# A change to a kernel

A Trainium2 kernel in Tile. Each change is traced through the code before it is run; then its result is given, and at the end why.

## The inputs

From the reference program:

~~~python
kernel_name = 'mk_gps_d1_gnn_r16_1fc262'
~~~

The reference program's inputs, by name, type and shape:

~~~text
x: float32 [3125, 256]
src: int32 [100000]
dst: int32 [100000]
L0_gnn_theta_w: float32 [256, 256]
L0_gnn_theta_b: float32 [256]
L0_gnn_phi_w: float32 [256, 256]
L0_gnn_phi_b: float32 [256]
L0_mix_w_qkv: float32 [1536, 256]
L0_mix_w_out: float32 [256, 512]
L0_mix_b_out: float32 [256]
L0_ffn_Wr: float32 [256, 8]
L0_ffn_br: float32 [8]
L0_ffn_ln_g: float32 [8, 256]
L0_ffn_ln_b: float32 [8, 256]
L0_ffn_W1: float32 [8, 256, 1024]
L0_ffn_b1: float32 [8, 1024]
L0_ffn_W2: float32 [8, 1024, 256]
L0_ffn_b2: float32 [8, 256]
~~~

## The kernel

This version passes the check below. Parts that the changes do not touch are left out, as marked.

~~~python
from contextlib import ExitStack
import concourse.bass as bass
import concourse.tile as tile
from concourse import mybir
from concourse._compat import with_exitstack
from concourse.masks import make_identity
F32 = mybir.dt.float32
BF16 = mybir.dt.bfloat16
I32 = mybir.dt.int32
I16 = mybir.dt.int16
U32 = mybir.dt.uint32
AF = mybir.ActivationFunctionType
OP = mybir.AluOpType
AX = mybir.AxisListType
PSUM = bass.MemoryType.PSUM
DRAM = bass.MemoryType.DRAM
P = 128
N = 3125
NT = 25
NP = NT * P
TAIL = N - (NT - 1) * P
D = 256
NE = 100000
T = 782
EP = P * T
HEADS, DH = 8, 64
INNER = HEADS * DH
E = 8
H = 1024
FC = H // P
DENSE = (5, 6, 7, 0, 1, 2, 3, 4)
# ... lines 32 to 50 stand in the diff
KR = EP // KEYS
DUMP = NP
MAGIC = 1597463007.0
@with_exitstack
def gps_layer(ctx: ExitStack, tc: tile.TileContext, x, src, dst, thetaT, phiT, gbias, wq, wkvT,
              woT, bout, wr, br, small, w12, b2, out):
    nc = tc.nc
    keep = ctx.enter_context(tc.tile_pool(name="keep", bufs=1))
    dram = ctx.enter_context(tc.tile_pool(name="dram", bufs=1, space=DRAM))
    clock = {"now": 0.0, "edges": 0, "tasks": 0, "pe": 0.0}
    def on_pe(us):
        clock["pe"] = max(clock["pe"], clock["now"]) + us / TICK
# ... lines 63 to 74 left out
    def move(queue, to, of):
        now = queue.dma_start(to, of)
        if moved:
            tc.add_manual_dep(now.ins, moved[-1].ins.name, mybir.DependencyInfo(
                mybir.DependencyClass.NoSync, mybir.DependencyReason.DATA), reason="issue order")
        moved[:] = [now]
# ... lines 81 to 85 left out
        for table, index, of in rows:
# ... lines 87 to 90 left out
    b_d = dram.tile([NP, D], F32, name="b_d")
# ... lines 92 to 95 left out
    ident = keep.tile([P, P], F32, name="ident")
    make_identity(nc, ident)
# ... lines 98 to 103 stand in the diff
    nc.gpsimd.iota(apart, pattern=[[1, P]], base=0, channel_multiplier=-1, allow_small_or_imprecise_dtypes=True)
    before = keep.tile([P, P], F32, name="before")
    nc.vector.tensor_scalar(before, apart, 0.0, None, op0=OP.is_gt)
# ... lines 107 to 112 left out
    following = to_next(ea, apart)
    one_less = ea.tile([P, P], F32, name="one_less")
    nc.vector.tensor_scalar(one_less, apart, 1.0, None, op0=OP.is_equal)
# ... lines 116 to 120 left out
    nc.gpsimd.iota(count, pattern=[[1, E]], base=0, channel_multiplier=0, allow_small_or_imprecise_dtypes=True)
# ... lines 122 to 124 left out
    nc.gpsimd.iota(node, pattern=[[P, NT]], base=0, channel_multiplier=1, allow_small_or_imprecise_dtypes=True)
    lane = node[:, 0:1]
# ... lines 127 to 129 left out
    nc.vector.tensor_scalar(real, lane, float(TAIL), None, op0=OP.is_lt)
# ... lines 131 to 134 left out
    SPLIT = GROUPS[0][0]
    xn_lo = keep.tile([P, SPLIT, D], F32, name="xn_lo")
    xn_hi = keep.tile([P, NT - SPLIT, D], F32, name="xn_hi")
# ... lines 138 to 140 left out
        rows = xn2(i).rearrange("p (c k) -> p c k", c=2)
# ... lines 142 to 147 left out
    wr_sb = keep.tile([P, 2, E], F32, name="wr_sb")
    br_sb = keep.tile([1, E], F32, name="br_sb")
# ... lines 150 to 163 stand in the diff
        return of[P * COL[g]:P * (COL[g] + n)].rearrange("(p t) -> p t", t=n)
    x_rows = x[0:(NT - 1) * P].rearrange("(i p) d -> p i d", p=P)
    def load_x():
        nc.vector.memset(x_sb[:, NT - 1, :], 0.0)
        for i0 in range(0, NT - 1, 6):
# ... lines 169 to 177 left out
        nc.vector.tensor_scalar(to, of, mean, rs, op0=OP.subtract, op1=OP.mult)
    def norm_stages(work, ps, i, wb=None, b_rows=None, held=None):
# ... lines 180 to 186 left out
        tr = ps.tile([P, 2, P], F32, name="tr")
# ... lines 188 to 202 left out
    def skewed(pieces, stages):
        pieces = list(pieces)
        for k in range(len(pieces) + max(ago for _, ago in stages)):
# ... lines 206 to 212 stand in the diff
            for k in range(2):
# ... lines 214 to 224 stand in the diff
        run = pool.tile([P, NT], F32, name="run")
        nc.vector.tensor_reduce(run, past_p, AX.X, OP.add)
        keys = {}
        def fetch():
# ... lines 229 to 245 stand in the diff
        nc.tensor.matmul(next_p, following[1], upto[:, 1:NT + 1], start=False, stop=True)
        yield 2
        has = pool.tile([P, NT], F32, name="has")
        nc.vector.tensor_tensor(has, upto[:, 0:NT], next_p, OP.is_gt)
        nc.vector.tensor_tensor(has, has, upto[:, 0:NT], OP.mult)
        for (i0, i1), most in bound:
            nc.vector.scalar_tensor_tensor(end_i[:, i0:i1], has[:, i0:i1], float(most), has[:, i0:i1], op0=OP.is_le,
                                           op1=OP.mult)
# ... lines 254 to 261 left out
        next_p = ps.tile([P, n], F32, name="mm")
# ... lines 263 to 272 left out
        nc.vector.tensor_scalar(dump, lane, float(DUMP), None, op0=OP.add)
# ... lines 274 to 279 left out
        rows = pool.tile([P, 2, P], F32, name="rows")
        for g in range(n):
            rows_p = ps.tile([P, 2, P], F32, name="mm")
# ... lines 283 to 289 left out
            rows = pool.tile([P, 2, P], F32, name="rows")
# ... lines 291 to 303 left out
        lt_p = ps.tile([P, 2, P], F32, name="mm")
# ... lines 305 to 314 left out
        cr_p = ps.tile([P, D], F32, name="mm")
# ... lines 316 to 324 left out
        r1 = work.tile([P, D], F32, name="r1", bufs=4)
# ... lines 326 to 328 left out
        am = ps.tile([P, 2 * D], F32, name="mm")
# ... lines 330 to 341 left out
        for _ in range(3):
# ... lines 343 to 347 left out
    def token_tile(work, ps, i, r1, slices, carried, top, top_i, newton=False, then=None,
# ... lines 349 to 353 left out
        for g in slices:
            picks.append(work.tile([P, P], F32, name="oh", bufs=G))
            nc.vector.tensor_scalar(picks[-1], apart, to_node[:, g, i:i + 1], None, op0=OP.is_equal)
        yield after(3)
        if also is not None:
# ... lines 359 to 365 stand in the diff
                yield 1
            nc.tensor.matmul(r2, picks[k], carried[g], start=(k == 0), stop=(k == len(slices) - 1))
# ... lines 368 to 374 left out
        nc.vector.scalar_tensor_tensor(xi, r1, 0.0, xi, op0=OP.max, op1=OP.add)
# ... lines 376 to 400 left out
        tr = ps.tile([P, 2, P], F32, name="mm")
# ... lines 402 to 408 left out
        lg = ps.tile([P, E], F32, name="mm")
# ... lines 410 to 416 left out
    def shares(ro, i0, i1, top, top_i, made, wait=0):
# ... lines 418 to 435 left out
    def slots(ro, ps, g, half, i0, i1, pick, taken, chosen=None):
        first, cap = GROUPS[g][0], CAPS[g]
# ... lines 438 to 443 left out
        cnt_p = ps.tile([P, 2, nt, E], F32, name="mm")
# ... lines 445 to 473 left out
        base = ro.tile([P, E], F32, name="base")
        nc.vector.tensor_scalar(base, count, float(cap), None, op0=OP.mult)
# ... lines 476 to 496 left out
    HALF = FC * D
    def first_of(w):
# ... lines 499 to 506 stand in the diff
            for k in range(0, 2 * HALF, HALF // 2):
                part = slice(k, k + HALF // 2)
                parts.append(lambda part=part: move(queue, w[:, part], w12[e, :, part]))
        return first_of(w[:, 0:HALF]), second_of(w[:, HALF:2 * HALF])
# ... lines 511 to 516 stand in the diff
            for f in range(FC):
# ... lines 518 to 524 stand in the diff
                if f in between:
                    between[f]()
                yield
            self.second(FC)
            self.behind = [hT, w2t, done, {}, parts, part]
# ... lines 530 to 540 left out
                    yp[r] = self.ps.tile([P, D], F32, name="yp")
# ... lines 542 to 550 left out
    class Stream:
        def __init__(self, wts, act, ps):
            self.wts, self.act, self.ps = wts, act, ps
            self.lots, self.through, self.open = [], set(), True
            self.held = {}
            self.parts = []
# ... lines 557 to 572 stand in the diff
            if 2 * v < len(self.lots) and ("xs", v) not in self.held and not self.on_chip(2 * v):
                xs = self.held["xs", v] = self.at(v % 2)
# ... lines 575 to 584 left out
        def turn(self, u):
            if ("hot", u) in self.held and ("tr", u) not in self.held:
                tr = self.held["tr", u] = self.ps.tile([P, 2, ROWS], F32, name="trf", bufs=1)
                i0, i1 = GROUPS[G - 2]
                hot = self.held["hot", u]
                for c in range(2):
# ... lines 591 to 597 stand in the diff
                tr = self.held["tr", u] = self.ps.tile([P, 2, ROWS], F32, name="trf", bufs=1)
                n = self.half(u)
# ... lines 600 to 605 left out
        def scaled(self, u):
            if ("tr", u) in self.held and ("xe", u) not in self.held:
# ... lines 608 to 628 stand in the diff
                        yield room()
                    units.behind = None
# ... lines 631 to 646 left out
                if u % 2 == 0:
                    ys = self.at(2) if v % 2 else self.act.tile([P, 4, D], F32, name="ys", bufs=1)
                def done(r, yp, u=u, ys=ys):
# ... lines 650 to 657 stand in the diff
                between = {4: lambda: self.turn(u + 1), 6: lambda: self.scaled(u + 1)}
# ... lines 659 to 662 left out
                if h == 0:
                    q += 1
                    if q:
                        between[7] = lambda: (self.next_w(q + 2, self.parts), self.part())
                at_step = dict(between)
# ... lines 668 to 674 stand in the diff
                dense_w[DENSE[k]] = self.held["w", q - 2 + k]
            dense_half(0, 1, xn_hi[:, 0:FC, :].rearrange("p i d -> p (i d)"), nc.scalar)
            clock["through"] = True
    def spread(pool, i, pick):
        by = pool.tile([P, 2, E], F32, name="by", bufs=1)
# ... lines 680 to 682 left out
    def dense_tile(act, ps, mm, i, shared, w, next_w, order=range(E), ready=None):
        tr = mm.tile([P, 2, P], F32, name="mm")
# ... lines 685 to 688 left out
        held = {}
# ... lines 690 to 693 left out
                held["xe", e] = act.tile([P, 2, ROWS], F32, name="xe")
                for c in range(2):
                    nc.vector.tensor_scalar(held["xe", e][:, c, 0:P], xT[:, c, :], sm[:, c, e:e + 1],
                                            sm[:, 2 + c, e:e + 1], op0=OP.mult, op1=OP.add)
# ... lines 698 to 702 left out
            bt_p = mm.tile([E, P], F32, name="mm")
# ... lines 704 to 708 left out
            bb = mm.tile([P, D], F32, name="mm")
            nc.tensor.matmul(bb, held["bt"], b2_sb, start=True, stop=True)
            nc.vector.tensor_add(x_sb[:, i, :], x_sb[:, i, :], bb)
        units = Units(ps, act, True)
# ... lines 713 to 728 left out
        for _ in units.last():
# ... lines 730 to 733 left out
        for _ in steps:
# ... lines 735 to 737 left out
    by_hand.enter_context(tc.manual_schedule(engines={ET.PE, ET.DVE, ET.Activation, ET.SP}))
    first = ExitStack()
    work = first.enter_context(tc.tile_pool(name="first", bufs=3))
# ... lines 741 to 750 stand in the diff
        of_slice = slice(COL[g], COL[g + 1] if g < G else T)
        move(nc.sync, srcI[:, of_slice], rows_of(src, g))
        move(nc.sync, dstI[:, of_slice], rows_of(dst, g))
    run_keys()
    b_rows = b_d.rearrange("(i p) d -> p i d", p=P)
    b_held = {}
    skewed((norm_stages(work, ps1, i, wb, b_rows, b_held) for i in range(NT)), ((4, 5), (3, 4), (2, 3), (1, 2), (0, 0)))
    first.close()
    ea = early.enter_context(tc.tile_pool(name="early2", bufs=1))
    wkv = ea.tile([P, 2, 2 * INNER], F32, name="wkv")
# ... lines 761 to 769 stand in the diff
        am_b = ea.tile([1, 3 * D], F32, name="am_b")
        move(nc.scalar, am_b[:, 0:D], bout)
# ... lines 772 to 776 left out
        low = ea.tile([1, D], F32, name="low")
        nc.vector.memset(low, NEG)
        zero = ea.tile([P, 1, D], F32, name="zero")
        nc.vector.memset(zero, 0.0)
# ... lines 781 to 788 stand in the diff
        move(nc.scalar, kept[:, STEPS[G - 1] - KEPT:STEPS[G - 1], :], zero.to_broadcast([P, KEPT, D]))
        for g, cap in enumerate(CAPS):
# ... lines 791 to 798 left out
    def order():
# ... lines 800 to 810 left out
        prev_p = mm.tile([P, n], F32, name="mm")
# ... lines 812 to 828 left out
        all_p = mm.tile([P, 1], F32, name="mm")
        nc.tensor.matmul(all_p, ones, bad[:, 0:1], start=True, stop=True)
        yield 2
        nc.vector.tensor_scalar(ok, all_p, 0.0, None, op0=OP.is_equal)
        yield 1
# ... lines 834 to 873 stand in the diff
        wkv_h = wkv.rearrange("p c (h e) -> p (c h) e", e=DH)
        nc.vector.tensor_reduce(wm, wkv_h, AX.X, OP.add)
        nc.vector.tensor_scalar(wm, wm, 1.0 / DH, None, op0=OP.mult)
        nc.vector.tensor_tensor(wkv_h, wkv_h, wm[:, :, None].to_broadcast([P, 4 * HEADS, DH]), OP.subtract)
    def mixer(i):
        kv = p2.tile([P, 2, INNER], F32, name="kv")
        for k in range(2):
# ... lines 881 to 898 stand in the diff
        kn = mixp.tile([P, HEADS, DH], F32, name="kn")
        nc.vector.tensor_tensor(kn, kv[:, 0, :].rearrange("p (h e) -> p h e", e=DH),
# ... lines 901 to 903 left out
        for r in range(4):
# ... lines 905 to 918 stand in the diff
            yield 2
            nc.scalar.copy(gs[:, r, :], gp)
        for c in range(2):
            mp = mm.tile([P, D], F32, name="mm")
# ... lines 923 to 927 left out
    def start(task, at=None):
        clock["tasks"] += 1
        tasks.append([clock["now"] if at is None else at, clock["tasks"], task])
    def tick():
        while True:
# ... lines 933 to 938 left out
            if wait is None:
# ... lines 940 to 944 left out
    at_hand = {}
# ... lines 946 to 956 stand in the diff
            return (at_hand["amp"] if name == "am" else mm).tile(shape, dt, name=name)
    both_ps = Both()
    carried = {}
    routed = set()
    def routed_tile(i, *args, **also):
        yield from token_tile(at_hand["tok"], both_ps, i, *args, **also)
        routed.add(i)
    def dispatch(g, half, i0, i1, top, top_i, taken):
# ... lines 965 to 971 stand in the diff
                      15 if g == G - 2 and half == 0 else 0)
        start(rest, clock["now"] + next(rest))
        if g == G - 2:
            yield from slots(ro, mm, g, half, i0, i1, made[0], taken, at_hand["ffn"].chosen)
            return
        yield from slots(ro, mm, g, half, i0, i1, made[0], taken)
        yield 9
        put = []
        for i in range(i0, i1):
            n = rows_in(i)
            for k in range(2):
                put.append((xs_d[g][:], slot_i[0:n, k, i:i + 1], xn2(i)[0:n]))
        scatter(*put)
    def group(g):
        i0, i1 = GROUPS[g]
        ro = at_hand["route"]
        top = ro.tile([P, i1 - i0, E], F32, name="top")
        top_i = ro.tile([P, i1 - i0, E], U32, name="top_i")
# ... lines 990 to 996 stand in the diff
        if g == G - 1:
# ... lines 998 to 1000 left out
            start(routed_tile(0, last_rows(at_hand["tok"], 0, rows), slices, carried, top[:, 0, :], top_i[:, 0, :],
                              newton=True, then=lambda: start(dense), also=ends, at_once=1))
# ... lines 1003 to 1008 left out
            clock["shared"] = True
# ... lines 1010 to 1016 stand in the diff
            start(routed_tile(i, last_rows(at_hand["tok"], i, rows), slices, carried, top[:, i - i0, :],
# ... lines 1018 to 1021 left out
        while any(t[2] is one for t in tasks for one in waiting):
            yield 1
# ... lines 1024 to 1034 stand in the diff
        nc.tensor.matmul(sum_p, ones[:, 0:1], bad, start=True, stop=True)
        yield 4
# ... lines 1037 to 1043 left out
    dense_w = {}
    def dense_half(e, k, to, queue=nc.sync):
        move(queue, to, w12[e, :, k * HALF:(k + 1) * HALF])
        dense_w.setdefault(e, {})[k] = (first_of, second_of)[k](to)
# ... lines 1048 to 1095 stand in the diff
        end_f = tok.tile([P, 1], F32, name="end_f", bufs=1)
        nc.vector.tensor_copy(end_f, end_i[:, 0:1])
        run_at = tok.tile([P, 1], F32, name="run_at", bufs=1)
        nc.vector.tensor_scalar(run_at, lane, float(STEPS[g]), None, op0=OP.mult)
        yield 2
        row_p = mm.tile([P, P], F32, name="mm")
        nc.tensor.transpose(row_p, end_f.to_broadcast([P, P]), ident)
        on_pe(0.3)
        yield 3
        row = tok.tile([P, P], F32, name="end_row", bufs=1)
        nc.vector.tensor_scalar(row, row_p, run_at, None, op0=OP.subtract)
        for j in range(KEPT):
            nc.vector.tensor_scalar(end_ones(j), row, float(1 + P * COL[g] + STEPS[g] - KEPT + j), None, op0=OP.is_equal)
            yield 1
        yield 2
        here_p = mm.tile([P, 1], F32, name="mm")
        for j in range(KEPT):
            nc.tensor.matmul(here_p, end_ones(j), ones[:, 0:1], start=(j == 0), stop=(j == KEPT - 1))
        on_pe(1.2)
        yield 3
        none = tok.tile([P, 1], F32, name="none_here", bufs=1)
        nc.vector.tensor_scalar(none, here_p, -1.0, -NEG, op0=OP.add, op1=OP.mult)
        nc.vector.scalar_tensor_tensor(end_i[:, 0:1], here_p, 0.0, end_f, op0=OP.is_equal, op1=OP.mult)
        ends["none"] = none
# ... lines 1120 to 1126 left out
            ends["rows"] = at_hand["tok"].tile([P, D], F32, name="kept", bufs=1)
# ... lines 1128 to 1131 left out
        rows = [y[:, k * (W // 2):k * (W // 2) + nt, :] for k in range(2)]
# ... lines 1133 to 1148 left out
        i0, i1 = GROUPS[g]
# ... lines 1150 to 1169 left out
        most = STEPS[g] - KEPT
        n = -(-most // W)
        at = [most * k // n for k in range(n + 1)] + [most + 4, STEPS[g]]
# ... lines 1173 to 1175 left out
    def folding():
        for g in range(G):
            last = None
            rows = s_d[1 + P * COL[g]:1 + P * COL[g + 1], :].rearrange("(p t) d -> p t d", t=STEPS[g])
            for w, (t0, n) in enumerate(starts(g)):
                for j in range(n):
                    while clock["edges"] < min(COL[g] + t0 + j + LAG, COL[G]):
                        yield 1
                    last = fold(wins[g, w], j, COL[g] + t0 + j, last)
                    if g == G - 1 and t0 + j >= STEPS[g] - KEPT:
                        start(pick_ends(t0 + j - STEPS[g] + KEPT, last), clock["now"] + 0.5)
                if g < G - 1 or t0 + n < STEPS[g]:
# ... lines 1188 to 1193 stand in the diff
    start(folding())
# ... lines 1195 to 1203 stand in the diff
        yield 12
        yield from mixer_product()
        yield 2
# ... lines 1207 to 1212 stand in the diff
            wins[g, w] = wide.tile([P, W, D], F32, name="g")
            for j in range(n):
# ... lines 1215 to 1229 left out
    with tc.If(wrong > 0), tc.tile_pool(name="general", bufs=1) as ge:
        flat_d = dram.tile([EP], I32, name="flat_d")
        dstI = ge.tile([P, T], I32, name="dstI")
        with tc.tile_pool(name="sort", bufs=1) as so, tc.tile_pool(name="sort_w", bufs=2) as sw, \
                tc.tile_pool(name="sort_p", bufs=1, space=PSUM) as ps:
            LOW = 64
# ... lines 1236 to 1267 left out
                base = sw.tile([P, LOW], F32, name="base")
# ... lines 1269 to 1277 left out
                    run_ = sw.tile([P, T], F32, name="run")
# ... lines 1279 to 1288 left out
            nc.sync.dma_start(flat_d.rearrange("(p t) -> p t", p=P), dstI)
        load_x()
# ... lines 1291 to 1297 stand in the diff
            yes = ag.tile([P, 1], F32, name="yes")
            nc.vector.memset(yes, 1.0)
# ... lines 1300 to 1316 left out
        with tc.tile_pool(name="all", bufs=2) as al, tc.tile_pool(name="all_w", bufs=2) as aw, \
                tc.tile_pool(name="all_p", bufs=2, space=PSUM) as ps, \
                tc.tile_pool(name="all_mm", bufs=1, space=PSUM) as pm:
            for i in range(NT):
                top = al.tile([P, 1, E], F32, name="top")
                top_i = al.tile([P, 1, E], U32, name="top_i")
                all_of(token_tile(al, pm, i, last_rows(al, i, s_d[:]), (0,), carried, top[:, 0, :], top_i[:, 0, :]))
                made = []
                all_of(shares(al, i, i + 1, top, top_i, made))
# ... lines 1326 to 1332 stand in the diff
                all_of(dense_tile(al, ps, pm, i, made, w, next_w))
def kernel(x, src, dst, L0_gnn_theta_w, L0_gnn_theta_b, L0_gnn_phi_w, L0_gnn_phi_b, L0_mix_w_qkv,
# ... lines 1335 to 1364 left out
    args = [nc.dram_tensor(k, v.shape, mybir.dt.from_np(v.dtype), kind="ExternalInput").ap()
            for k, v in arrays.items()]
    args.append(nc.dram_tensor("out", (N, D), F32, kind="ExternalOutput").ap())
# ... lines 1368 to 1370 left out
~~~

## The check

Each version is built for the chip and then run in the instruction-level simulator with its race detector on. The run must end, and the outputs must be finite and agree with the reference within bounds. A version can fail by a data race, a semaphore race, a deadlock, NaN or inf, wrong values, a read of memory that it has not written, or a refusal by the build. The simulator fills memory that was never written with NaN and refuses most reads of bytes that still belong to an earlier tile. Tile gives a tile its slot at its first write; tiles of one tag take their slots in the order in which the code first writes them, while other ready work may be reordered; a deadlock over slots is found when the kernel is built.

## Change 1, to the kernel above

~~~diff
--- before.py
+++ after.py
@@ -32,19 +32,23 @@
 SM = 4 + FC
 EPS = 1e-5
 NEG = -1.0e38
-GROUPS = ((12, 25), (5, 12), (1, 5), (0, 1))
-STEPS = (240, 195, 194, 126)
-CAPS = (512, 256, 176)
-LOT = (256, 256, 176)
+GROUPS = ((11, 25), (4, 11), (1, 4), (0, 1))
+STEPS = (263, 209, 157, 98)
+CAPS = (512, 256, 128)
+LOT = (256, 256, 128)
+PARTS = (2, 2, 1)
 G = len(GROUPS)
 COL = [sum(STEPS[:g]) for g in range(G + 1)]
-FIRST = 4
+FIRST = 16
+CHUNK = 4
+PIECES = ((0, 12), (12, 25))
 REST = T - COL[G]
 W = 8
 WN = 5
 KEPT = 6
-LAG, STORED, PER_MIX = 6, 4, 6
+LAG, STORED, PER_MIX = 6, 4, 5
 PER_TILE = (5, 7, 4)
+PACE = (4.5, 3.5, 176)
 TICK = 1.25
 ROWS = 256
 KEYS = 391
@@ -98,6 +102,18 @@
     win = ExitStack()
     wide = win.enter_context(tc.tile_pool(name="win", bufs=WN))
     mm = win.enter_context(tc.tile_pool(name="mm", bufs=2, space=PSUM))
+    shared_by = win.enter_context(tc.tile_pool(name="shared_by", bufs=1))
+    big = shared_by.tile([P, 2, 4 * H], F32, name="big")
+    ring = shared_by.tile([P, 14, ROWS], F32, name="ring")
+    flat = big.rearrange("p k n -> p (k n)")
+    KEY_HOME = 20
+    bT = flat[:, 0:2 * NP].rearrange("p (h n) -> p h n", h=2)
+    of_ring = ring.rearrange("p k n -> p (k n)")
+    LONG = 13 * P // 2
+    masks = [flat[:, 2 * NP + k * LONG:2 * NP + (k + 1) * LONG].bitcast(BF16) for k in range(2)]
+    halves = [of_ring[:, k * NP // 2:(k + 1) * NP // 2] for k in range(2)]
+    no_edge = halves[1][0:FIRST].bitcast(BF16)
+    unread = halves[0][:, 0:LONG].bitcast(BF16)
     early = ExitStack()
     ea = early.enter_context(tc.tile_pool(name="early", bufs=1))
     apart = keep.tile([P, P], F32, name="apart")
@@ -150,14 +166,17 @@
     b2_sb = keep.tile([E, D], F32, name="b2_sb")
     sm = keep.tile([P, SM, E], F32, name="sm")
     table = keep.tile([P, 1], F32, name="table")
-    no_edge = keep.tile([P, FIRST, NT], F32, name="no_edge")
+    most = keep.tile([P, 2, 2, FIRST], F32, name="most")
+    of_first = keep.tile([FIRST, D], F32, name="of_first")
+    row_of = keep.tile([FIRST, FIRST], BF16, name="row_of")
     bad = keep.tile([P, 2 * G - 1], F32, name="bad")
     share = keep.tile([P, 2, NT], F32, name="share")
     slot_i = keep.tile([P, 2, NT], I32, name="slot_i")
     from_i = keep.tile([P, 2, NT], I32, name="from_i")
     full = keep.tile([P, E], F32, name="full")
     place = keep.tile([P, CAPS[G - 2]], I16, name="place")
-    nc.gpsimd.iota(place, pattern=[[1, 2], [2, CAPS[G - 2] // 2]], base=1, channel_multiplier=0)
+    nc.gpsimd.iota(place, pattern=[[1, CAPS[G - 2]]], base=1, channel_multiplier=0)
+    nc.vector.tensor_copy(row_of, ident[0:FIRST, 0:FIRST])
     nc.vector.memset(bad, 0.0)
     def rows_of(of, g):
         n = STEPS[g] if g < G else REST
@@ -206,7 +225,7 @@
             for stage, ago in stages:
                 if 0 <= k - ago < len(pieces):
                     next(pieces[k - ago], None)
-    def search(pool, work, ps, flat):
+    def search(pool, work, ps, flat, home, scratch=None):
         table = flat.rearrange("(r t) -> r t", t=KEYS)
         ends = work.tile([P, 2], I32, name="ends")
         with nc.allow_non_contiguous_dma(reason="one edge of each run"):
@@ -214,11 +233,11 @@
                 move(nc.sync, ends[:, k:k + 1], table[k * P:(k + 1) * P, KEYS - 1:KEYS])
         ends_f = work.tile([P, 2], F32, name="ends_f")
         nc.vector.tensor_copy(ends_f, ends)
-        row = work.tile([P, NP], I16, name="row")
+        row = scratch[0] if scratch else work.tile([P, NP], I16, name="row")
         nc.gpsimd.iota(row, pattern=[[1, NP]], base=0, channel_multiplier=0)
         past_p = ps.tile([P, NT, 2], F32, name="past_p")
         for k in range(2):
-            past = work.tile([P, NP], BF16, name="past")
+            past = scratch[1] if scratch else work.tile([P, NP], BF16, name="past")
             nc.vector.tensor_scalar(past, row, ends_f[:, k:k + 1], None, op0=OP.is_le)
             for i in range(NT):
                 nc.tensor.matmul(past_p[:, i, k:k + 1], past[:, i * P:(i + 1) * P], one_h, start=True, stop=True)
@@ -229,17 +248,17 @@
             run_i = pool.tile([P, NT], I32, name="run_i")
             nc.vector.tensor_copy(run_i, run)
             for i in reversed(range(NT)):
-                keys[i] = pool.tile([P, KEYS], I32, name=f"keys{i}")
+                keys[i] = home(i)
                 gather(keys[i], table, run_i[:, i:i + 1])
         return run, keys, fetch
-    def places(pool, ps, run, keys, bound, following):
+    def places(pool, ps, run, keys, bound, following, pause=2):
         upto = pool.tile([P, NT + 1], F32, name="upto")
         nc.vector.memset(upto[:, NT:NT + 1], 0.0)
         for i in reversed(range(NT)):
             hit = pool.tile([P, KEYS], BF16, name="hit", bufs=2)
             nc.vector.tensor_scalar(hit, keys[i], node[:, i:i + 1], 0.0, op0=OP.is_ge, op1=OP.add,
                                     accum_out=upto[:, i:i + 1])
-            yield 2
+            yield pause
         nc.vector.scalar_tensor_tensor(upto[:, 0:NT], run, float(KEYS), upto[:, 0:NT], op0=OP.mult, op1=OP.add)
         next_p = ps.tile([P, NT], F32, name="mm")
         nc.tensor.matmul(next_p, following[0], upto[:, 0:NT], start=True, stop=False)
@@ -359,7 +378,7 @@
             while "rows" not in also:
                 yield 0.5
             nc.vector.tensor_max(r1, r1, also["rows"])
-            nc.vector.tensor_max(r1[0:FIRST, :], r1[0:FIRST, :], also["first"])
+            nc.vector.tensor_max(r1[0:FIRST, :], r1[0:FIRST, :], of_first)
         r2 = ps.tile([P, D + 1], F32, name="am")
         for k, g in enumerate(slices):
             while g not in carried:
@@ -499,8 +518,7 @@
         return w.rearrange("p (c f k) -> p c f k", c=2, f=FC)
     def second_of(w):
         return w.rearrange("p (f d) -> p f d", f=FC)
-    def load_w(pool, e, queue, parts=None):
-        w = pool.tile([P, 2 * HALF], F32, name="w")
+    def load_w(w, e, queue, parts=None):
         if parts is None:
             move(queue, w, w12[e])
         else:
@@ -511,6 +529,11 @@
     class Units:
         def __init__(self, ps, act, whole=False):
             self.ps, self.act, self.behind, self.whole = ps, act, None, whole
+        def hidden(self):
+            if self.act is not at_hand.get("act"):
+                return self.act.tile([P, ROWS], F32, name="hT", bufs=14)
+            clock["hidden"] = (clock.get("hidden", -1) + 1) % 14
+            return ring[:, clock["hidden"], :]
         def run(self, e, w1t, xe, w2t, done, between, parts, part):
             n = parts * part
             hT = []
@@ -518,7 +541,7 @@
                 hp = self.ps.tile([P, ROWS], F32, name="hp")
                 for c in range(2):
                     nc.tensor.matmul(hp[:, 0:n], w1t[:, c, f, :], xe[:, c, 0:n], start=(c == 0), stop=(c == 1))
-                hT.append(self.act.tile([P, ROWS], F32, name="hT", bufs=14))
+                hT.append(self.hidden())
                 nc.scalar.activation(hT[f][:, 0:n], hp[:, 0:n], AF.Gelu, bias=sm[:, 4 + f, e:e + 1])
                 on_pe(n / P * 0.43)
                 self.second(f)
@@ -557,16 +580,18 @@
         def add(self, g):
             self.lots += [(g, e, h) for e in range(E) for h in range(CAPS[g] // LOT[g])]
         def half(self, u):
-            return LOT[self.lots[u][0]] // 2
+            g = self.lots[u][0]
+            return LOT[g] // PARTS[g]
         def two(self, what, v):
             g, e, h = self.lots[2 * v]
             rows = what[g][e * CAPS[g]:e * CAPS[g] + 2 * LOT[g]]
-            return rows.rearrange("(k p s) d -> p k s d", p=LOT[g] // 2, k=2 * LOT[g] // CAPS[g])
+            return rows.rearrange("(k p s) d -> p k s d", p=self.half(2 * v), k=2 * LOT[g] // CAPS[g])
         def at(self, to):
             return xn_hi[:, 4 * to:4 * to + 4, :]
         def as_two(self, rows, v):
             g = self.lots[2 * v][0]
-            return rows[0:LOT[g] // 2].rearrange("p (k s) d -> p k s d", k=2 * LOT[g] // CAPS[g])
+            of = rows[0:self.half(2 * v), 0:2 * PARTS[g], :]
+            return of.rearrange("p (k s) d -> p k s d", k=2 * LOT[g] // CAPS[g])
         def on_chip(self, u):
             return u < len(self.lots) and self.lots[u][0] == G - 2
         def rows(self, v):
@@ -591,7 +616,7 @@
                     for i in range(i0, i1):
                         nc.tensor.matmul(tr[:, c, 0:CAPS[G - 2]], xn2(i)[:, c * P:(c + 1) * P], hot[:, i - i0, :],
                                          start=(i == i0), stop=(i == i1 - 1))
-                on_pe(2.4)
+                on_pe(1.5)
                 if u + 1 == len(self.lots):
                     dense_half(0, 0, xn_lo[:, 1:1 + FC, :].rearrange("p i d -> p (i d)"), nc.scalar)
             elif ("xs", u // 2) in self.held and ("tr", u) not in self.held:
@@ -608,21 +633,27 @@
                 e = self.lots[u][1]
                 xe = self.held["xe", u] = self.act.tile([P, 2, ROWS], F32, name="xe")
                 for c in range(2):
-                    n = 2 * self.half(u)
+                    n = LOT[self.lots[u][0]]
                     nc.scalar.activation(xe[:, c, 0:n], self.held["tr", u][:, c, 0:n], AF.Identity,
                                          bias=sm[:, 2 + c, e:e + 1], scale=sm[:, c, e:e + 1])
         def next_w(self, q, parts=None):
             if q < (G - 1) * E:
-                self.held["w", q] = load_w(self.wts, q % E, nc.scalar, parts)
+                self.held["w", q] = load_w(self.wts[q % 3], q % E, nc.scalar, parts)
         def part(self):
             if self.parts:
                 self.parts.pop(0)()
+        def more_w(self):
+            while "firsts" not in clock:
+                yield 1
+            for k in range(1, 3):
+                self.next_w(k)
+                yield 25
         def go(self):
             units = Units(self.ps, self.act)
             u, q = 0, -1
-            for k in range(3):
-                self.next_w(k)
-                yield 25
+            self.next_w(0)
+            start(self.more_w())
+            yield 25
             while True:
                 if u == len(self.lots):
                     for _ in units.last():
@@ -650,8 +681,8 @@
                     g, e, h = self.lots[u]
                     n = self.half(u)
                     nc.tensor.matmul(yp[0:n, :], ident[0:E, e:e + 1].to_broadcast([E, n]), b2_sb, start=False, stop=True)
-                    nc.scalar.copy(ys[0:n, u % 2 * 2 + r, :], yp[0:n, :])
-                    if u % 2 and r:
+                    nc.scalar.copy(ys[0:n, u % 2 * PARTS[g] + r, :], yp[0:n, :])
+                    if u % 2 and r == PARTS[g] - 1:
                         move(nc.scalar, self.two(ys_d, u // 2), self.as_two(ys, u // 2))
                         if u + 1 == len(self.lots) or self.lots[u + 1][0] != g:
                             self.through.add(g)
@@ -668,7 +699,7 @@
                 for f in (0, 2, 5):
                     between[f] = lambda f=f: (self.part(), at_step.get(f, int)())
                 w1t, w2t = self.held["w", q]
-                for _ in units.run(e, w1t, self.held["xe", u], w2t, done, between, 2, self.half(u)):
+                for _ in units.run(e, w1t, self.held["xe", u], w2t, done, between, PARTS[g], self.half(u)):
                     yield room()
                 u += 1
             for k in range(3):
@@ -741,10 +772,15 @@
     once = first.enter_context(tc.tile_pool(name="once", bufs=1))
     ps1 = first.enter_context(tc.tile_pool(name="first_p", bufs=2, space=PSUM))
     ps0 = first.enter_context(tc.tile_pool(name="past_p", bufs=1, space=PSUM))
-    wb = once.tile([P, 2, D], F32, name="wb")
+    wb = ea.tile([P, 2, D], F32, name="wb")
     move(nc.scalar, am_w[:, :, 0:D], thetaT.rearrange("(c p) o -> p c o", p=P))
     move(nc.scalar, wb, phiT.rearrange("(c p) o -> p c o", p=P))
-    run, keys, run_keys = search(ea, once, ps0, dst)
+    more_keys = wide.tile([P, W, D], F32, name="g").rearrange("p j d -> p (j d)").bitcast(I32)
+    held_keys = flat.bitcast(I32)
+    def key_home(i):
+        of, at = (held_keys, i) if i < KEY_HOME else (more_keys, i - KEY_HOME)
+        return of[:, at * KEYS:(at + 1) * KEYS]
+    run, keys, run_keys = search(ea, once, ps0, dst, key_home, (halves[0].bitcast(I16), halves[1].bitcast(BF16)))
     load_x()
     nc.vector.tensor_sub(wb, wb, am_w[:, :, 0:D])
     for g in range(G + 1):
@@ -761,9 +797,10 @@
     move(nc.scalar, wkv, wkvT.rearrange("(c p) e -> p c e", p=P))
     mixp = early.enter_context(tc.tile_pool(name="mix", bufs=2))
     p1 = early.enter_context(tc.tile_pool(name="p1", bufs=1, space=PSUM))
+    p3 = early.enter_context(tc.tile_pool(name="p3", bufs=1, space=PSUM))
     p2 = early.enter_context(tc.tile_pool(name="p2", bufs=2, space=PSUM))
-    wq_sb = ea.tile([P, INNER // P, D], F32, name="wq_sb")
-    wo_sb = ea.tile([P, INNER // P, D], F32, name="wo_sb")
+    column = ea.tile([P, FIRST * NT], I16, name="column")
+    nc.gpsimd.iota(column, pattern=[[1, FIRST * NT]], base=0, channel_multiplier=0)
     ok = ea.tile([P, 1], F32, name="ok")
     cuts(dstI, 0, STEPS[0])
     def loads():
@@ -781,8 +818,6 @@
         yield 20
         nc.vector.tensor_add(bias[:, 0:D], am_b[:, D:2 * D], am_b[:, 2 * D:3 * D])
         nc.vector.tensor_copy(bias[:, D:2 * D], am_b[:, 0:D])
-        move(nc.scalar, wq_sb, wq.rearrange("(r p) d -> p r d", p=P))
-        move(nc.scalar, wo_sb, woT.rearrange("(r p) o -> p r o", p=P))
         yield 10
         move(nc.scalar, s_d[0:1, :], low)
         kept = s_d[1 + P * COL[G - 1]:1 + P * COL[G], :].rearrange("(p t) d -> p t d", t=STEPS[G - 1])
@@ -834,40 +869,100 @@
         firsts = [dstI[:, COL[g]:COL[g] + 1] for g in range(G)]
         lasts = [dstI[:, COL[g + 1] - 1:COL[g + 1]] for g in range(G)]
         yield from borders(ea, mm, firsts, lasts, ok, following)
-        yield 4
-        yield from first_nodes()
-        yield 80
-        yield from places(ea, mm, run, keys, [(GROUPS[g], P * COL[g + 1]) for g in range(G)], following)
+    def one_bank():
+        if "ffp" in at_hand:
+            return at_hand["ffp"].tile([P, 2, ROWS], F32, name="trf", bufs=1).rearrange("p c n -> p (c n)")
+        return p3.tile([P, 2 * ROWS], F32, name="bank")
     def first_nodes():
         part = ea.tile([P, REST], I32, name="part")
         nc.vector.tensor_scalar(part, srcI[:, COL[G]:T], P - 1, None, op0=OP.bitwise_and)
         low = ea.tile([P, REST], F32, name="of_lane")
-        nc.vector.tensor_scalar(low, part, lane, None, op0=OP.subtract)
+        nc.vector.tensor_copy(low, part)
         part = ea.tile([P, REST], I32, name="part")
         nc.vector.tensor_scalar(part, srcI[:, COL[G]:T], 7, None, op0=OP.logical_shift_right)
         high = ea.tile([P, REST], F32, name="of_tile")
         nc.vector.scalar_tensor_tensor(high, dstI[:, COL[G]:T], float(NT), part, op0=OP.mult, op1=OP.add)
-        nc.vector.tensor_scalar(high, high, lane, None, op0=OP.subtract)
         yield 1
-        counts = no_edge.rearrange("p k i -> p (k i)")
-        some = 7
-        for t0 in range(0, REST, some):
-            n = min(some, REST - t0)
-            ones_of = []
-            for name, at, width in (("lanes", low, P), ("tiles", high, FIRST * NT)):
-                ones_of.append(ea.tile([P, some, width], BF16, name=name))
-                nc.vector.tensor_tensor(ones_of[-1][:, 0:n, :], apart[:, None, 0:width].to_broadcast([P, n, width]),
-                                        at[:, t0:t0 + n, None].to_broadcast([P, n, width]), OP.is_equal)
-                yield 2
-            count_p = mm.tile([P, FIRST * NT], F32, name="mm")
-            for t in range(n):
-                nc.tensor.matmul(count_p, ones_of[0][:, t, :], ones_of[1][:, t, :], start=(t == 0), stop=(t == n - 1))
-            yield 3
-            if t0 == 0:
-                nc.vector.tensor_copy(counts, count_p)
-            else:
-                nc.vector.tensor_tensor(counts, counts, count_p, OP.add)
-        nc.vector.tensor_scalar(counts, counts, 0.5, NEG, op0=OP.is_lt, op1=OP.mult)
+        count_p = one_bank()[:, 0:FIRST * NT]
+        for t in range(REST):
+            lanes = ea.tile([P, P], BF16, name="lanes", bufs=4)
+            nc.vector.tensor_scalar(lanes, column[:, 0:P], low[:, t:t + 1], None, op0=OP.is_equal)
+            tiles = ea.tile([P, FIRST * NT], BF16, name="tiles", bufs=4)
+            nc.vector.tensor_scalar(tiles, column, high[:, t:t + 1], None, op0=OP.is_equal)
+            yield 0.4
+            nc.tensor.matmul(count_p, lanes, tiles, start=(t == 0), stop=(t == REST - 1))
+            yield 0.4
+        yield 2
+        counts = ea.tile([P, FIRST, NT], F32, name="counts")
+        nc.scalar.copy(counts.rearrange("p k i -> p (k i)"), count_p)
+        yield 2
+        for i0 in range(0, NT, CHUNK):
+            n = min(CHUNK, NT - i0)
+            rows_p = one_bank()[0:FIRST].rearrange("k (i p) -> k i p", p=P)
+            for i in range(n):
+                nc.tensor.transpose(rows_p[:, i, :], counts[:, :, i0 + i], ident)
+            yield 2
+            nc.vector.tensor_scalar(no_edge[:, i0 * P:(i0 + n) * P], rows_p[:, 0:n, :].rearrange("k i p -> k (i p)"), 0.5,
+                                    NEG, op0=OP.is_lt, op1=OP.mult)
+            yield 1
+        start(no_edges())
+        start(first_maxima())
+    def turned():
+        for i0 in range(0, NT, CHUNK):
+            n = min(CHUNK, NT - i0)
+            bt_p = p2.tile([P, 2, CHUNK, P], F32, name="kv")
+            for h in range(2):
+                for at, of, j, some in spans(i0, n):
+                    for c in range(2):
+                        nc.tensor.matmul(bt_p[:, h, at:at + some, :], wb[:, c, h * P:(h + 1) * P],
+                                         of[:, j:j + some, c * P:(c + 1) * P], start=(c == 0), stop=(c == 1))
+            yield 2.5
+            nc.scalar.copy(bT[:, :, i0 * P:(i0 + n) * P], bt_p[:, :, 0:n, :].rearrange("p h i n -> p h (i n)"))
+            yield 0.5
+        clock["turned"] = True
+    def spans(i0, n):
+        low = max(0, min(n, SPLIT - i0))
+        return [(at, of, j, some) for at, of, j, some in ((0, xn_lo, i0, low), (low, xn_hi, i0 + low - SPLIT, n - low))
+                if some]
+    firsts = {"masked": 0, "done": 0}
+    tasks_of = [(k, piece) for k in range(FIRST) for piece in range(len(PIECES))]
+    def no_edges():
+        for u, (k, piece) in enumerate(tasks_of):
+            while firsts["done"] < u - 1:
+                yield 1
+            first, last = PIECES[piece]
+            for i0 in range(first, last, CHUNK):
+                n = min(CHUNK, last - i0) * P
+                mask_p = one_bank()
+                clock["bank"] = True
+                nc.tensor.matmul(mask_p[:, 0:n], row_of[:, k:k + 1].to_broadcast([FIRST, P]),
+                                 no_edge[:, i0 * P:i0 * P + n], start=True, stop=True)
+                yield 0.8
+                nc.scalar.copy(masks[u % 2][:, (i0 - first) * P:(i0 - first) * P + n], mask_p[:, 0:n])
+                clock.pop("bank")
+                yield 0.2
+            firsts["masked"] = u + 1
+    def first_maxima():
+        for u, (k, piece) in enumerate(tasks_of):
+            while firsts["masked"] <= u:
+                yield 1
+            first, last = PIECES[piece]
+            n = (last - first) * P
+            for h in range(2):
+                nc.vector.tensor_tensor_reduce(unread[:, 0:n], bT[:, h, first * P:last * P], masks[u % 2][:, 0:n], 1.0, NEG,
+                                               op0=OP.add, op1=OP.max, accum_out=most[:, piece, h, k:k + 1])
+                yield PACE[0] if clock["now"] < PACE[2] else PACE[1]
+            firsts["done"] = u + 1
+        nc.vector.tensor_max(most[:, 0], most[:, 0], most[:, 1])
+        rows_p = one_bank()[0:FIRST, 0:2 * P].rearrange("k (h p) -> k h p", p=P)
+        clock["bank"] = True
+        for h in range(2):
+            nc.tensor.transpose(rows_p[:, h, :], most[:, 0, h, :], ident)
+        on_pe(0.5)
+        yield 4
+        nc.vector.tensor_copy(of_first, rows_p.rearrange("k c p -> k (c p)"))
+        clock.pop("bank")
+        clock["firsts"] = True
     dots_p = p1.tile([P, 4, P], F32, name="dots_p")
     def mixer_weights():
         wm = ea.tile([P, 2 * 2 * HEADS], F32, name="wm")
@@ -881,18 +976,18 @@
             for c in range(2):
                 nc.tensor.matmul(kv[:, k, :], xnT(i, c), wkv[:, c, k * INNER:(k + 1) * INNER],
                                  start=(c == 0), stop=(c == 1))
-        yield 6
+        yield 4
         sq = mixp.tile([P, 2 * HEADS, DH], F32, name="sq")
         nc.scalar.activation(sq, kv.rearrange("p k (h e) -> p (k h) e", e=DH), AF.Square)
         vn = mixp.tile([P, INNER], F32, name="vn")
         nc.scalar.copy(vn, kv[:, 1, :])
-        yield 3
+        yield 2
         var = mixp.tile([P, 2 * HEADS], F32, name="var")
         nc.vector.tensor_reduce(var, sq, AX.X, OP.add)
         yield 2
         rs = mixp.tile([P, 2 * HEADS], F32, name="rsk")
         nc.scalar.activation(rs, var, AF.Sqrt, bias=eps, scale=1.0 / DH)
-        yield 2
+        yield 1.5
         nc.vector.reciprocal(rs, rs)
         both = mixp.tile([P, HEADS], F32, name="both")
         nc.vector.tensor_mul(both, rs[:, 0:HEADS], rs[:, HEADS:2 * HEADS])
@@ -905,14 +1000,18 @@
             nc.tensor.matmul(dots_p[:, r, :], vn[:, r * P:(r + 1) * P], knf[:, r * P:(r + 1) * P],
                              start=(i == 0 and r == 0), stop=(i == NT - 1), skip_group_check=True)
     def mixer_product():
-        yield 6
-        dt = ea.tile([P, 4, P], F32, name="dt")
+        wq_sb = mixp.tile([P, INNER // P, D], F32, name="sq")
+        move(nc.scalar, wq_sb, wq.rearrange("(r p) d -> p r d", p=P))
+        wo_sb = mixp.tile([P, INNER // P, D], F32, name="sq")
+        move(nc.scalar, wo_sb, woT.rearrange("(r p) o -> p r o", p=P))
+        yield 8
+        dt = mixp.tile([P, 4, P], F32, name="vn")
         nc.vector.memset(dt, 0.0)
         for s in range(2):
             half = slice(s * DH, (s + 1) * DH)
             nc.vector.tensor_scalar(dt[half, :, half], dots_p[half, :, half], 1.0 / N, None, op0=OP.mult)
         yield 1
-        gs = ea.tile([P, 4, D], F32, name="gs")
+        gs = wkv[:, 0, :].rearrange("p (r d) -> p r d", r=4)
         for r in range(4):
             gp = mm.tile([P, D], F32, name="mm")
             nc.tensor.matmul(gp, dt[:, r, :], wo_sb[:, r, :], start=True, stop=True)
@@ -946,11 +1045,13 @@
     chain = []
     def open_late():
         early.close()
-        for name, n in (("tok", 2), ("route", 1), ("wts", 3), ("act", 2), ("first", 1)):
+        for name, n in (("tok", 2), ("route", 1), ("wts", 1), ("act", 2)):
             at_hand[name] = late.enter_context(tc.tile_pool(name=name, bufs=n))
         at_hand["ffp"] = late.enter_context(tc.tile_pool(name="ffp", bufs=2, space=PSUM))
         at_hand["amp"] = late.enter_context(tc.tile_pool(name="amp", bufs=1, space=PSUM))
-        at_hand["ffn"] = Stream(at_hand["wts"], at_hand["act"], at_hand["ffp"])
+        third = at_hand["wts"].tile([P, 4 * H], F32, name="w")
+        at_hand["w"] = [third, big[:, 0, :], big[:, 1, :]]
+        at_hand["ffn"] = Stream(at_hand["w"], at_hand["act"], at_hand["ffp"])
         start(at_hand["ffn"].go())
     class Both:
         def tile(self, shape, dt, name):
@@ -965,7 +1066,7 @@
         ro = at_hand["route"]
         while not all(i in routed for i in range(i0, i1)) or len(taken) < half:
             yield 1
-        yield 1
+        yield 3.2 if g == 0 else 1
         made = []
         at = i0 - GROUPS[g][0]
         rest = shares(ro, i0, i1, top[:, at:at + i1 - i0, :], top_i[:, at:at + i1 - i0, :], made,
@@ -990,7 +1091,6 @@
         rows = s_d[0:1 + P * COL[g + 1], :]
         slices = range(g + 1)
         if g == G - 2:
-            clock["tokens"] = True
             at_hand["ffn"].chosen = ro.tile([P, i1 - i0, E], F32, name="chosen")
         start(carry(at_hand["tok"], mm, g, clock["last"], chain, carried), clock["now"] + (0.5 if g == G - 1 else 0))
         yield STORED if g < G - 1 else 0
@@ -1010,7 +1110,9 @@
             return
         taken = []
         half = (i0 + i1 + 1) // 2
-        waiting = [dispatch(g, 0, i0, half, top, top_i, taken), dispatch(g, 1, half, i1, top, top_i, taken)]
+        if g == G - 2:
+            half = i1
+        waiting = [dispatch(g, k, a, b, top, top_i, taken) for k, (a, b) in enumerate(((i0, half), (half, i1))) if a < b]
         for one in waiting:
             start(one)
         for i in range(i0, i1):
@@ -1024,11 +1126,9 @@
         yield 1 if g == G - 2 else 5
         at_hand["ffn"].add(g)
         at_hand["ffn"].open = g < G - 2
-        if g == 1:
-            start(first_maxima())
         if g == G - 2:
-            clock["routed"] = True
             start(verdict())
+            start(last_ends())
     odd = keep.tile([1, 1], I32, name="odd")
     def verdict():
         sum_p = mm.tile([1, 2 * G - 1], F32, name="mm")
@@ -1048,48 +1148,11 @@
     def next_dense(k):
         if k < 3:
             e = DENSE[k + 5]
-            dense_w[e] = load_w(at_hand["wts"], e, nc.scalar)
+            dense_w[e] = load_w(at_hand["w"][k], e, nc.scalar)
     ends = {}
-    def first_maxima():
-        i0 = GROUPS[1][0]
-        of_k = xn_lo[:, i0:i0 + FIRST, :]
-        b_rows = b_d.rearrange("(i p) d -> p i d", p=P)
-        def bring(i):
-            if i < NT:
-                move(nc.sync, xn_lo[:, SPLIT - 2 + i % 2, :], b_rows[:, i, :])
-        bring(0)
-        yield 8
-        for i in range(NT):
-            bring(i + 1)
-            b = xn_lo[:, SPLIT - 2 + i % 2, :]
-            while "tokens" in clock and "routed" not in clock:
-                yield 1
-            for k in range(FIRST):
-                if i == 0:
-                    nc.vector.tensor_scalar(of_k[:, k, :], b, no_edge[:, k, 0:1], None, op0=OP.add)
-                else:
-                    nc.vector.scalar_tensor_tensor(of_k[:, k, :], b, no_edge[:, k, i:i + 1], of_k[:, k, :], op0=OP.add,
-                                                   op1=OP.max)
-                yield 1.4
-        most = at_hand["first"].tile([P, 2, FIRST], F32, name="most")
-        for c in range(2):
-            tr = mm.tile([P, FIRST, P], F32, name="mm")
-            for k in range(FIRST):
-                nc.tensor.transpose(tr[:, k, :], of_k[:, k, c * P:(c + 1) * P], ident)
-            on_pe(1.2)
-            yield 4
-            nc.vector.tensor_reduce(most[:, c, :], tr, AX.X, OP.max)
-            yield 2
-        rows_p = mm.tile([FIRST, 2, P], F32, name="mm")
-        for c in range(2):
-            nc.tensor.transpose(rows_p[:, c, :], most[:, c, :], ident)
-        on_pe(0.5)
-        yield 4
-        ends["first"] = at_hand["first"].tile([FIRST, D], F32, name="first")
-        nc.vector.tensor_copy(ends["first"], rows_p.rearrange("k c p -> k (c p)"))
-        yield from last_ends()
     def end_ones(j):
-        return xn_lo[:, SPLIT - KEPT // 2:SPLIT, :].rearrange("p i (c k) -> p (i c) k", k=P)[:, j, :]
+        of = xn_lo[:, SPLIT - 2:SPLIT, :] if j < 4 else xn_hi[:, 12:14, :]
+        return of.rearrange("p i (c k) -> p (i c) k", k=P)[:, j % 4, :]
     def last_ends():
         g = G - 1
         tok = at_hand["tok"]
@@ -1188,6 +1251,8 @@
                     move(nc.sync, rows[:, t0:t0 + n, :], wins[g, w][:, 0:n, :])
             clock["last"] = last
             if g == 0:
+                while "bank" in clock:
+                    yield 0.1
                 open_late()
             start(group(g))
     wins = {}
@@ -1195,9 +1260,10 @@
     start(loads(), 1)
     start(order(), 8)
     def mixers():
-        yield 4
+        yield 16
         mixer_weights()
-        yield 6
+        while "turned" not in clock:
+            yield 1
         for i in range(NT):
             start(mixer(i))
             yield PER_MIX
@@ -1207,6 +1273,9 @@
         for i in range(*GROUPS[0]):
             start(without_edges(mm, i))
             yield 3
+    start(places(ea, mm, run, keys, [(GROUPS[g], P * COL[g + 1]) for g in range(G)], following, 1), 0.5)
+    start(first_nodes(), 24)
+    start(turned(), 30)
     start(mixers())
     for g in range(G):
         for w, (t0, n) in enumerate(starts(g)):
@@ -1291,7 +1360,7 @@
         with tc.tile_pool(name="again", bufs=1) as ag, tc.tile_pool(name="again_w", bufs=2) as aw, \
                 tc.tile_pool(name="again_mm", bufs=2, space=PSUM) as ps, \
                 tc.tile_pool(name="again_p", bufs=1, space=PSUM) as ps1:
-            run, keys, run_keys = search(ag, ag, ps1, flat_d)
+            run, keys, run_keys = search(ag, ag, ps1, flat_d, lambda i: ag.tile([P, KEYS], I32, name=f"keys{i}"))
             run_keys()
             following = to_next(ag, apart)
             all_of(places(ag, ps, run, keys, [((0, NT), EP)], following))
@@ -1326,7 +1395,7 @@
                 w = {}
                 def next_w(e):
                     if e + 3 < E:
-                        w[e + 3] = load_w(aw, e + 3, nc.sync)
+                        w[e + 3] = load_w(aw.tile([P, 2 * HALF], F32, name="w"), e + 3, nc.sync)
                 for e in range(-3, 0):
                     next_w(e)
                 spread(al, i, made[0])
~~~

### Trace

1. The hunks, in order.
 - Constants: GROUPS, STEPS, CAPS, LOT, FIRST and PER_MIX change; PARTS, CHUNK, PIECES and PACE are new.
 - New pool `shared_by` holds `big` and `ring`, with the views `bT`, `masks`, `halves`, `no_edge`, `unread`.
 - `most`, `of_first` and `row_of` are added; `place` has a plain pattern.
 - `search` takes `home` and `scratch`; `places` takes `pause`.
 - Token tile 0 reads `of_first`; `load_w` fills a given buffer.
 - `Units.hidden` rotates `ring`.
 - `Stream` uses PARTS, fixed weight buffers and `more_w`.
 - `wb` moves to `ea`; keys live in `flat` and in a "g" tile; `p3` and `column` are new.
 - `first_nodes` and `first_maxima` are rewritten; `turned` and `no_edges` are new.
 - The mixer's scratch is reused; `open_late`, `dispatch`, `last_ends` and `end_ones` move; tasks start at new times.

2. Sizes of the views. `big` is 2*4096 = 8192 words. Keys 0..19 take 20*391 = 7820; the other five take 1955 of the 8*256 = 2048 words of a "g" tile. `bT` takes 6400, and the masks take 2*832 more, ending at 8064. `ring` has 14*256 = 3584 words, and the halves end at 3200. A mask of 832 words is 1664 BF16 = 13*128, the longer piece. `unread` ends at word 832, while `no_edge` begins at 1600. All bounds hold and live views do not overlap, apart from keys against `bT`.

3. Does `turned` overwrite keys that are still to be read? `places` starts at 0.5 and reads one tile per `yield 1`, so tile 0 is read near 24.5. `turned` starts at 30 and first writes `bT` at 32.5. The reads are traced first, so the copy is ordered behind them. The "g" tile's keys 24..20 are read in the first five steps, long before a sixth "g" tile needs its slot.

4. Counts. STEPS sum to 727, so REST is 55. `high` reaches 15*25+24 = 399, inside 400 columns: 1600 bytes of one bank. `start=(t == 0)` opens the group and t=54 ends it, then ACT copies to `counts`. Each transpose takes [128,16] F32 to [16,128], at most four per bank; the last chunk has n=1. `no_edge` gets 0 or -1e38, finite in BF16.

5. PSUM. Early: mm 2, p1 1, p3 1, p2 two tiles of 4 KiB = 4 banks; total 8. `bt_p` is [P,2,4,128], the same two banks as `kv`. Late: hp 2, trf 1, yp 2, amp 1, mm 2 = 8. Both fit exactly.

6. `turned` at the split. For i0=8, `spans` gives (0, xn_lo, 8, 3) and (3, xn_hi, 0, 1). The inner c loop finishes the first group before the second one's `start`, and the Trainium skill says that the first matmul of a group clears bits, not data. So the first span's values survive. i0=12 gives xn_hi from 1, and i0=24 gives one tile, index 13, the last of 14.

7. Masks. The matmul has K=16 and M=128 from a broadcast column, with N at most 512. Zero times -1e38 stays finite. `while firsts["done"] < u - 1` lets u=2 write mask 0 only after task 0's two reductions; `masked <= u` holds the reader back. At u=31 the same pair applies. The reduction takes F32 and BF16 from SBUF on one start partition, with an F32 `accum_out` in `most`. Indices (piece, h, k) are all filled before the `tensor_max`. The transposes then give feature h*128+p, which `of_first` copies in order.

8. Can `one_bank` block PE? Before `open_late` it is the p3 slot, and each reader is traced before the next writer; `"bank" in clock` keeps the close of `early` away from a held bank. Afterwards it shares the single `trf` slot with `turn`. A mask matmul between `turn(u+1)` and `scaled(u+1)` would wait for an ACT read behind PE work still to come: a cycle. Does this occur?

9. Times. `first_nodes` runs 24 + 55*0.8 + 4 + 7*3, about 93. The reductions take 9 per task until 176 and 7 after: about 9 tasks, then 23*7 = 161, ending near 340. Group 0's last fold needs edge count 268; its 14 token tiles at `PER_TILE` 5 last begin near 340, followed by the tile's chain, the dispatch, the scatter and `yield 5` before `add`. The stream has no lot until then, so `turn` and `hidden` come after the masks. The same margin protects `no_edge` and `unread` in `ring`. The margin is in ticks and part of the tile chain is left out.

10. Weights. `more_w` waits for `firsts`, so `big` is not loaded over `bT` or the masks. At `between[7]`, with q>=1, the buffer of q-1 is reloaded while `second(FC)` of the older unit is untraced. Is its w2 hit? The part moved there is the first quarter, all w1. The second quarter follows at f=0 and w2's halves at f=2 and 5 of the next unit, after `second(FC)`. q=1 loads w3 into buffer 0; at the end q=21..23 sit in 0..2, matching `next_dense(k)`.

11. `ring` reuse. Unit u has slots 0..7, unit u+1 has 8..13, 0, 1. Slot 0 is rewritten at f=6, after `second(0..5)` of the unit behind. Lines of `second` are left out; a walk through the f values in step would have used hT[0] by then.

12. Lots of 128. `half` is 128 with PARTS 1; `two` has k=2, s=1, and `as_two` takes two columns. `place` 1..128 matches slot = p. `ys` uses column u%2, and the store happens at r=0. Unit counts 16, 8, 8 keep pairs within a group. With one dispatch, `half = i1`, so index 0 covers tiles 1..3; unused `bad` columns stay zero from the memset. What `slots` does only for its second half is left out.

13. Mixer scratch. "sq" is 4 KiB, as are `wq_sb` and `wo_sb`; "vn" fits `dt`. `gs` overwrites `wkv[:, 0, :]` after all kv matmuls, which are each mixer's first step. Mixers start near 52 and end near 177; the remainder finishes before `early.close()` near 269.

14. `end_ones` uses xn_lo tiles 9, 10 and xn_hi tile 12. `at(0..2)` ends at 11, and `dense_half` uses xn_lo 1..8 and xn_hi 0..7. So there is no clash. Whether `pick_ends` waits for `none` is left out. The SBUF total cannot be formed: 46 KiB is added, while 32 KiB of weights, the keys and the scratch go.

15. Weighing. No printed line leads to a certain fault. The riskiest access is `ring` and `trf` shared between the mask tasks and the stream; what closes it is that lots come only from `add(0)` after the token tiles, with `while "firsts" not in clock` guarding the weights. The remainder is unseen timing and space. The forecast is a pass.

Verdict before the run: it passes the check (chance of passing: 72 in 100).

### Result

The version passed the check. It also gave the right result on a Trainium2 chip.

## Why change 1 passed

A near version deadlocked:

~~~text
DeadlockException: Deadlock detected!
Tile mm_4192 (needed by I-4193, InstMatmult from kernel.py::934) is waiting for a slot of tag 'mm' (without tag= or offset=, a tile's tag is its name) of pool 'mm' (bufs=2); all of that tag's slots are held by mm_4182, mm_4186.
If the tiles on a line above must be live at the same time, raise bufs= for their tag or give some of them another tag.
  line 1424, in kernel: with tile.TileContext(nc) as tc:
~~~

From that version to this one (the hunks that bear on the fault; 9 others are left out):

~~~diff
--- before.py
+++ after.py
@@ -870,4 +870,8 @@
         lasts = [dstI[:, COL[g + 1] - 1:COL[g + 1]] for g in range(G)]
         yield from borders(ea, mm, firsts, lasts, ok, following)
+    def one_bank():
+        if "ffp" in at_hand:
+            return at_hand["ffp"].tile([P, 2, ROWS], F32, name="trf", bufs=1).rearrange("p c n -> p (c n)")
+        return p3.tile([P, 2 * ROWS], F32, name="bank")
     def first_nodes():
         part = ea.tile([P, REST], I32, name="part")
@@ -880,5 +884,5 @@
         nc.vector.scalar_tensor_tensor(high, dstI[:, COL[G]:T], float(NT), part, op0=OP.mult, op1=OP.add)
         yield 1
-        count_p = p3.tile([P, FIRST * NT], F32, name="count_p")
+        count_p = one_bank()[:, 0:FIRST * NT]
         for t in range(REST):
             lanes = ea.tile([P, P], BF16, name="lanes", bufs=4)
@@ -895,5 +899,5 @@
         for i0 in range(0, NT, CHUNK):
             n = min(CHUNK, NT - i0)
-            rows_p = mm.tile([FIRST, CHUNK, P], F32, name="mm")
+            rows_p = one_bank()[0:FIRST].rearrange("k (i p) -> k i p", p=P)
             for i in range(n):
                 nc.tensor.transpose(rows_p[:, i, :], counts[:, :, i0 + i], ident)
@@ -931,9 +934,11 @@
             for i0 in range(first, last, CHUNK):
                 n = min(CHUNK, last - i0) * P
-                mask_p = mm.tile([P, CHUNK * P], F32, name="mm")
+                mask_p = one_bank()
+                clock["bank"] = True
                 nc.tensor.matmul(mask_p[:, 0:n], row_of[:, k:k + 1].to_broadcast([FIRST, P]),
                                  no_edge[:, i0 * P:i0 * P + n], start=True, stop=True)
                 yield 0.8
                 nc.scalar.copy(masks[u % 2][:, (i0 - first) * P:(i0 - first) * P + n], mask_p[:, 0:n])
+                clock.pop("bank")
                 yield 0.2
             firsts["masked"] = u + 1
@@ -950,5 +955,6 @@
             firsts["done"] = u + 1
         nc.vector.tensor_max(most[:, 0], most[:, 0], most[:, 1])
-        rows_p = mm.tile([FIRST, 2, P], F32, name="mm")
+        rows_p = one_bank()[0:FIRST, 0:2 * P].rearrange("k (h p) -> k h p", p=P)
+        clock["bank"] = True
         for h in range(2):
             nc.tensor.transpose(rows_p[:, h, :], most[:, 0, h, :], ident)
@@ -956,4 +962,5 @@
         yield 4
         nc.vector.tensor_copy(of_first, rows_p.rearrange("k c p -> k (c p)"))
+        clock.pop("bank")
         clock["firsts"] = True
     dots_p = p1.tile([P, 4, P], F32, name="dots_p")
@@ -1242,4 +1252,6 @@
             clock["last"] = last
             if g == 0:
+                while "bank" in clock:
+                    yield 0.1
                 open_late()
             start(group(g))
~~~

The easiest place to break was the PSUM slot of the mask matmuls, which run beside many tasks that share tag `mm`. The near version wrote `mask_p = mm.tile([P, CHUNK * P], F32, name="mm")`. Counting down from that hunk's header, the message's kernel.py::934 is `nc.tensor.matmul(mask_p[:, 0:n], row_of...`: it waited for an `mm` slot while mm_4182 and mm_4186 held both. The message does not name the holders' code. Likely they belonged to interleaved tasks whose readers could not run until later PE work, which stood behind this matmul in hand-scheduled order.

The passing version takes the mask from `one_bank()`. While `early` is open that is the single `bank` slot of `p3`. Its users follow one another: `first_nodes` reads its last tile before it starts `no_edges`; each mask's `nc.scalar.copy` is traced before the next `one_bank()`; `first_maxima` takes the bank after the last mask. `while "bank" in clock` keeps `open_late` from closing `early` between a mask's matmul and its copy. Afterwards `one_bank` shares the one-slot `trf` with `turn`, which has no lots until `add(0)`.

The rule is the message's: a tile needing a slot waits while other tiles hold all `bufs` slots of its tag.

The trace in hindsight. The forecast was right. Step 8 decided it: it asked whether `one_bank` could block PE, closed the `p3` part by trace order, and left `trf` to step 9's margin. It did not name contention on `mm`, which broke the near version.

Step 9's "about 93" omits the `yield 1` before `count_p`: 24 + 1 + 44 + 4 + 21 = 94. The margin survives. Step 2 exempts only keys against `bT`, but the masks, words 6400 to 8064 of `flat`, also lie on keys 16..19, which end at word 7820; the key reads that step 3 places before 25, ahead of the first mask near 94, keep that reuse safe too.

The result settles the doubts on `trf` order, SBUF space and `ring` reuse for this version. The tick margin of step 9, `second` in step 11, the tail of `slots` in step 12 and the `none` order in step 14 rested on left-out lines or estimates.

To carry over. When a task is added that interleaves with others under a hand-written schedule, check whether its PSUM tiles share a tag with tasks that hold a slot over several steps, and whether each reader is traced before that tag's next first write.
